# Attention output gating and normalisation: work moved from Pool to the Vector engine and split into a gate step and a norm step

A Trainium2 kernel in raw Bass, reviewed for correctness before it was run.

## The reference

~~~python
import numpy as np
import jax
import jax.numpy as jnp
def _softmax(x, axis=-1):
    return jax.nn.softmax(x, axis=axis)
def _gelu(x):
    return jax.nn.gelu(x, approximate=True)
def _silu(x):
    return jax.nn.silu(x)
def _sigmoid(x):
    return jax.nn.sigmoid(x)
def _layernorm(x, axis=-1, eps=1e-05):
    m = jnp.mean(x, axis=axis, keepdims=True)
    v = jnp.var(x, axis=axis, keepdims=True)
    return (x - m) / jnp.sqrt(v + eps)
def _scatter_add(tgt, idx, src, axis=0):
    return tgt.at[idx].add(src)
def _segment_sum(src, seg, n):
    return jax.ops.segment_sum(src, seg, n)
kernel_name = 'mk_adaln_d1_jaxref_r8_e18a4b'
def setup_inputs(seed: int=0):
    np.random.seed(seed)
    _w = jnp.asarray
    def _L0_attn_setup():
        import jax, jax.numpy as jnp
        import numpy as np
        B, L, HID = (2, 512, 256)
        H, D = (16, HID // 16)
        C = 64
        LOWR = 16
        GLN = 16.0
        EPS = 1e-05
        def _gla_forward(x, Wq, Wk, Wv, Wg1, Wg2, bg2, Wgate, norm_w, Wo):
            Bx, Lx, _ = x.shape
            NC = Lx // C
            scale = D ** (-0.5)
            def heads(y):
                return y.reshape(Bx, Lx, H, D).transpose(0, 2, 1, 3)
            q = heads(x @ Wq)
            k = heads(x @ Wk)
            v = heads(x @ Wv)
            gk = heads(jax.nn.log_sigmoid(x @ Wg1 @ Wg2 + bg2) / GLN)
            def chunked(y):
                return y.reshape(Bx, H, NC, C, D).transpose(2, 0, 1, 3, 4)
            qc, kc, vc = (chunked(q), chunked(k), chunked(v))
            Gc = jnp.cumsum(chunked(gk), axis=3)
            tril = jnp.tril(jnp.ones((C, C), bool))
            S0 = jnp.zeros((Bx, H, D, D), jnp.float32)
            def step(S, inp):
                Q, K, V, G = inp
                Gbase = G[:, :, 0]
                qg = Q * scale * jnp.exp(G)
                o_inter = jnp.einsum('bhld,bhdv->bhlv', qg, S)
                Qh = Q * jnp.exp(G - Gbase[:, :, None]) * scale
                Kh = K * jnp.exp(Gbase[:, :, None] - G)
                A = jnp.einsum('bhld,bhsd->bhls', Qh, Kh)
                A = jnp.where(tril, A, 0.0)
                o_intra = jnp.einsum('bhls,bhsv->bhlv', A, V)
                glast = G[:, :, -1]
                Ks = K * jnp.exp(glast[:, :, None] - G)
                S_new = S * jnp.exp(glast)[..., None] + jnp.einsum('bhld,bhlv->bhdv', Ks, V)
                return (S_new, o_inter + o_intra)
            S_final, o_chunks = jax.lax.scan(step, S0, (qc, kc, vc, Gc))
            o = o_chunks.transpose(1, 3, 0, 2, 4).reshape(Bx, Lx, H, D)
            o = o_chunks.transpose(1, 2, 0, 3, 4).reshape(Bx, H, Lx, D).transpose(0, 2, 1, 3)
            o = o * jax.lax.rsqrt(jnp.mean(o * o, axis=-1, keepdims=True) + EPS) * norm_w
            o = o.reshape(Bx, Lx, HID)
            g = x @ Wgate
            o = o * (g * jax.nn.sigmoid(g))
            return (o @ Wo, S_final)
        def _reference_tuple_inner(x, Wq, Wk, Wv, Wg1, Wg2, bg2, Wgate, norm_w, Wo):
            return _gla_forward(x, Wq, Wk, Wv, Wg1, Wg2, bg2, Wgate, norm_w, Wo)
        key = jax.random.key(seed)
        ks = jax.random.split(key, 10)
        s = lambda fan_in: 1.0 / np.sqrt(fan_in)
        return {'x': jax.random.normal(ks[0], (B, L, HID), jnp.float32), 'Wq': jax.random.normal(ks[1], (HID, HID), jnp.float32) * s(HID), 'Wk': jax.random.normal(ks[2], (HID, HID), jnp.float32) * s(HID), 'Wv': jax.random.normal(ks[3], (HID, HID), jnp.float32) * s(HID), 'Wg1': jax.random.normal(ks[4], (HID, LOWR), jnp.float32) * s(HID), 'Wg2': jax.random.normal(ks[5], (LOWR, HID), jnp.float32) * s(LOWR), 'bg2': jax.random.normal(ks[6], (HID,), jnp.float32) * 0.1, 'Wgate': jax.random.normal(ks[7], (HID, HID), jnp.float32) * s(HID), 'norm_w': jnp.ones((D,), jnp.float32), 'Wo': jax.random.normal(ks[8], (HID, HID), jnp.float32) * s(HID)}
    _L0_attn_in = _L0_attn_setup()
    def _L0_ffn_setup():
        import jax, jax.numpy as jnp
        import numpy as np
        B, T, C = (2, 128, 256)
        E, TOPK = (8, 2)
        F_MOE = 176
        F_SHARED = 704
        key = jax.random.key(seed)
        ks = jax.random.split(key, 9)
        s = 0.02
        return {'x': jax.random.normal(ks[0], (B, T, C), dtype=jnp.float32), 'gate_w': jax.random.normal(ks[1], (E, C), dtype=jnp.float32) * s, 'expert_fc1': jax.random.normal(ks[2], (E, F_MOE, C), dtype=jnp.float32) * s, 'expert_fc2': jax.random.normal(ks[3], (E, F_MOE, C), dtype=jnp.float32) * s, 'expert_proj': jax.random.normal(ks[4], (E, C, F_MOE), dtype=jnp.float32) * s, 'shared_fc1': jax.random.normal(ks[5], (F_SHARED, C), dtype=jnp.float32) * s, 'shared_fc2': jax.random.normal(ks[6], (F_SHARED, C), dtype=jnp.float32) * s, 'shared_proj': jax.random.normal(ks[7], (C, F_SHARED), dtype=jnp.float32) * s, 'shared_gate_w': jax.random.normal(ks[8], (1, C), dtype=jnp.float32) * s}
    _L0_ffn_in = _L0_ffn_setup()
    _L0_c = _w((lambda *s: np.random.randn(*s).astype(np.float32) * 0.05)(2, 256))
    _L0_wmod = _w((lambda *s: np.random.randn(*s).astype(np.float32) * 0.05)(256, 6 * 256) * 256 ** (-0.5))
    _d = {'L0_attn_x': _L0_attn_in['x'], 'L0_attn_Wq': _L0_attn_in['Wq'], 'L0_attn_Wk': _L0_attn_in['Wk'], 'L0_attn_Wv': _L0_attn_in['Wv'], 'L0_attn_Wg1': _L0_attn_in['Wg1'], 'L0_attn_Wg2': _L0_attn_in['Wg2'], 'L0_attn_bg2': _L0_attn_in['bg2'], 'L0_attn_Wgate': _L0_attn_in['Wgate'], 'L0_attn_norm_w': _L0_attn_in['norm_w'], 'L0_attn_Wo': _L0_attn_in['Wo'], 'L0_ffn_gate_w': _L0_ffn_in['gate_w'], 'L0_ffn_expert_fc1': _L0_ffn_in['expert_fc1'], 'L0_ffn_expert_fc2': _L0_ffn_in['expert_fc2'], 'L0_ffn_expert_proj': _L0_ffn_in['expert_proj'], 'L0_ffn_shared_fc1': _L0_ffn_in['shared_fc1'], 'L0_ffn_shared_fc2': _L0_ffn_in['shared_fc2'], 'L0_ffn_shared_proj': _L0_ffn_in['shared_proj'], 'L0_ffn_shared_gate_w': _L0_ffn_in['shared_gate_w'], 'L0_c': _L0_c, 'L0_wmod': _L0_wmod}
    _x0 = _d['L0_attn_x']
    _d['L0_attn_x'] = jax.random.normal(jax.random.fold_in(jax.random.key(seed), 1), (2, 1024, 256), dtype=_x0.dtype)
    del _x0
    return _d
def reference(L0_attn_x, L0_attn_Wq, L0_attn_Wk, L0_attn_Wv, L0_attn_Wg1, L0_attn_Wg2, L0_attn_bg2, L0_attn_Wgate, L0_attn_norm_w, L0_attn_Wo, L0_ffn_gate_w, L0_ffn_expert_fc1, L0_ffn_expert_fc2, L0_ffn_expert_proj, L0_ffn_shared_fc1, L0_ffn_shared_fc2, L0_ffn_shared_proj, L0_ffn_shared_gate_w, L0_c, L0_wmod):
    def _L0_attn_ref(x, Wq, Wk, Wv, Wg1, Wg2, bg2, Wgate, norm_w, Wo):
        import jax, jax.numpy as jnp
        import numpy as np
        B, L, HID = (2, 512, 256)
        H, D = (16, HID // 16)
        C = 64
        LOWR = 16
        GLN = 16.0
        EPS = 1e-05
        def _gla_forward(x, Wq, Wk, Wv, Wg1, Wg2, bg2, Wgate, norm_w, Wo):
            Bx, Lx, _ = x.shape
            NC = Lx // C
            scale = D ** (-0.5)
            def heads(y):
                return y.reshape(Bx, Lx, H, D).transpose(0, 2, 1, 3)
            q = heads(x @ Wq)
            k = heads(x @ Wk)
            v = heads(x @ Wv)
            gk = heads(jax.nn.log_sigmoid(x @ Wg1 @ Wg2 + bg2) / GLN)
            def chunked(y):
                return y.reshape(Bx, H, NC, C, D).transpose(2, 0, 1, 3, 4)
            qc, kc, vc = (chunked(q), chunked(k), chunked(v))
            Gc = jnp.cumsum(chunked(gk), axis=3)
            tril = jnp.tril(jnp.ones((C, C), bool))
            S0 = jnp.zeros((Bx, H, D, D), jnp.float32)
            def step(S, inp):
                Q, K, V, G = inp
                Gbase = G[:, :, 0]
                qg = Q * scale * jnp.exp(G)
                o_inter = jnp.einsum('bhld,bhdv->bhlv', qg, S)
                Qh = Q * jnp.exp(G - Gbase[:, :, None]) * scale
                Kh = K * jnp.exp(Gbase[:, :, None] - G)
                A = jnp.einsum('bhld,bhsd->bhls', Qh, Kh)
                A = jnp.where(tril, A, 0.0)
                o_intra = jnp.einsum('bhls,bhsv->bhlv', A, V)
                glast = G[:, :, -1]
                Ks = K * jnp.exp(glast[:, :, None] - G)
                S_new = S * jnp.exp(glast)[..., None] + jnp.einsum('bhld,bhlv->bhdv', Ks, V)
                return (S_new, o_inter + o_intra)
            S_final, o_chunks = jax.lax.scan(step, S0, (qc, kc, vc, Gc))
            o = o_chunks.transpose(1, 3, 0, 2, 4).reshape(Bx, Lx, H, D)
            o = o_chunks.transpose(1, 2, 0, 3, 4).reshape(Bx, H, Lx, D).transpose(0, 2, 1, 3)
            o = o * jax.lax.rsqrt(jnp.mean(o * o, axis=-1, keepdims=True) + EPS) * norm_w
            o = o.reshape(Bx, Lx, HID)
            g = x @ Wgate
            o = o * (g * jax.nn.sigmoid(g))
            return (o @ Wo, S_final)
        def _reference_tuple_inner(x, Wq, Wk, Wv, Wg1, Wg2, bg2, Wgate, norm_w, Wo):
            return _gla_forward(x, Wq, Wk, Wv, Wg1, Wg2, bg2, Wgate, norm_w, Wo)
        return _reference_tuple_inner(x, Wq, Wk, Wv, Wg1, Wg2, bg2, Wgate, norm_w, Wo)[0]
    def _L0_ffn_ref(x, gate_w, expert_fc1, expert_fc2, expert_proj, shared_fc1, shared_fc2, shared_proj, shared_gate_w):
        import jax, jax.numpy as jnp
        import numpy as np
        B, T, C = (2, 128, 256)
        E, TOPK = (8, 2)
        F_MOE = 176
        F_SHARED = 704
        b, t, c = x.shape
        xf = x.reshape(-1, c)
        n = xf.shape[0]
        router = xf @ gate_w.T
        probs = jax.nn.softmax(router.astype(jnp.float32), axis=1).astype(x.dtype)
        top_p, top_i = jax.lax.top_k(probs, TOPK)
        combine = jnp.zeros((n, E), dtype=x.dtype).at[jnp.arange(n)[:, None], top_i].set(top_p)
        h1 = jnp.einsum('nc,efc->enf', xf, expert_fc1)
        h2 = jnp.einsum('nc,efc->enf', xf, expert_fc2)
        h = jax.nn.silu(h1) * h2
        out_e = jnp.einsum('enf,ecf->enc', h, expert_proj)
        y = jnp.einsum('ne,enc->nc', combine, out_e)
        s1 = xf @ shared_fc1.T
        s2 = xf @ shared_fc2.T
        shared = jax.nn.silu(s1) * s2 @ shared_proj.T
        y = y + jax.nn.sigmoid(xf @ shared_gate_w.T) * shared
        return y.reshape(b, t, c)
    x = L0_attn_x
    mod = (_silu(L0_c) @ L0_wmod).reshape(L0_c.shape[0], 6, 1, -1)
    sa, ca, ga, sb, cb, gb = (mod[:, 0], mod[:, 1], mod[:, 2], mod[:, 3], mod[:, 4], mod[:, 5])
    ga = (2 * (ga >= 0) - 1) * jnp.maximum(jnp.abs(ga), 0.25)
    gb = (2 * (gb >= 0) - 1) * jnp.maximum(jnp.abs(gb), 0.25)
    h = _layernorm(x, axis=-1) * (1 + ca) + sa
    x = x + ga * _L0_attn_ref(h, L0_attn_Wq, L0_attn_Wk, L0_attn_Wv, L0_attn_Wg1, L0_attn_Wg2, L0_attn_bg2, L0_attn_Wgate, L0_attn_norm_w, L0_attn_Wo)
    h = _layernorm(x, axis=-1) * (1 + cb) + sb
    x = x + gb * _L0_ffn_ref(h, L0_ffn_gate_w, L0_ffn_expert_fc1, L0_ffn_expert_fc2, L0_ffn_expert_proj, L0_ffn_shared_fc1, L0_ffn_shared_fc2, L0_ffn_shared_proj, L0_ffn_shared_gate_w)
    return x
_drawn_inputs = setup_inputs
def setup_inputs(seed=0):
    import zlib
    import numpy as np
    out = dict(_drawn_inputs(seed))
    spreads = {'L0_attn_norm_w': (1.0, 0.2)}
    factors = {'L0_attn_Wg1': 3.544,
     'L0_attn_Wg2': 3.31,
     'L0_attn_bg2': 7.201,
     'L0_ffn_gate_w': 8.0,
     'L0_ffn_expert_fc1': 8.0,
     'L0_ffn_expert_fc2': 8.0,
     'L0_ffn_expert_proj': 8.0,
     'L0_ffn_shared_fc1': 8.0,
     'L0_ffn_shared_fc2': 8.0,
     'L0_ffn_shared_proj': 8.0,
     'L0_ffn_shared_gate_w': 8.0}
    for name, (base, spread) in spreads.items():
        noise = np.random.default_rng([zlib.crc32(name.encode()), seed]).standard_normal(out[name].shape)
        drawn = base * np.exp(spread * noise) if base else spread * noise
        out[name] = jnp.asarray(drawn.astype(out[name].dtype))
    for name, factor in factors.items():
        out[name] = (out[name] * factor).astype(out[name].dtype)
    return out
~~~

## The kernel before

This version passed the check below.

Parts that the change does not touch are left out, as marked.

~~~python
from contextlib import ExitStack
import concourse.bass as bass
from concourse import mybir
F32 = mybir.dt.float32
U32 = mybir.dt.uint32
I32 = mybir.dt.int32
ALU = mybir.AluOpType
ACT = mybir.ActivationFunctionType
AX_X = mybir.AxisListType.X
P = 128
BATCH, SEQ, HID = 2, 1024, 256
HEADS, HEAD = 16, 16
CHUNK = 64
LOWR = 16
GATE_NORM = 16.0
EPS = 1e-5
NE, TOPK, FE, FS = 8, 2, 176, 704
TOK = BATCH * SEQ
KC = HID // P
NTILE = TOK // P
BLK = 512
NBLK = TOK // BLK
BPB = SEQ // BLK
TPB = BLK // P
CPB = BLK // CHUNK
NPAIR = P // 32
FTS = (FS + P - 1) // P
ETILES = 39
ESLOTS = 40
EGRP = 8
EPAIRS = (ETILES + 1) // 2
# ... lines 32 to 34 left out
EPW = ODD0 + FE
XPAIRS = EGRP // 2
ESTRIDE = TOK + P
SPARE = ESLOTS - TOPK * TOK // P
XS_ROWS = NE * ESTRIDE + SPARE * P
NTH = NTILE // 2
HX = HID + 7
NOWHERE = 1 << 20
TRAIN = 8
X_TOK, X_W0, X_BATCH, X_TURN, X_DW, X_NONE, X_EXP = range(HID, HX)
NROUT = NE + 1
SCALE = HEAD ** -0.5
FTAIL = FS - (FTS - 1) * P
SH_F = [(f * P, min(P, FS - f * P)) for f in range(FTS)]
BANKS = {("G", 0): 0, ("G", 1): 1, ("V", 0): 0, ("HT", 0): 3, ("HT", 1): 1, ("K", 0): 1, ("RT", 0): 3, ("RX", 0): 3, ("K", 1): 0,
         ("Q", 0): 2, ("Q", 1): 0, ("V", 1): 1, ("KT", 0): 2, ("KT", 1): 3, ("XT", 0): 0, ("XT", 1): 1, ("WO", 0): 2,
         ("LR", 0): 3, ("WO", 1): 1, ("Z", 0): 2, ("Z", 1): 3}
MASK_ORDER = (2, 3, 0, 1)
FIRST_BANKS = {("V", 0): 4, ("K", 0): 5, ("K", 1): 2, ("Q", 0): 3}
TAIL_BANKS = {1: (3, 2), 2: (4, 5), 3: (0, 1), 4: (3, 2), 5: (4,)}
# ... lines 55 to 123 left out
SHARED_PARTS = [(kind, blk, i) for blk in range(NBLK - 1)
                for kind, n in (("U", FTS), ("D", 1)) for i in range(n)]
EARLY_UP = 1
SHARED_PARTS += [("U", NBLK - 1, f) for f in range(EARLY_UP)]
FILL_PLACES = [(4, "gates", 1), (4, "half", 1), (4, "second", 1), (4, "norm", 4), (4, "stats", 1), (4, "ln", 3),
               (4, "transposed", 2), (4, "top2", 1), (4, "scatter", len(SHARED_PARTS))]
FILL = {}
# ... lines 131 to 133 left out
UNITS = unit_order()
TURN = {key: n for n, (key, _) in enumerate(UNITS)}
BANK_OF = dict(UNITS)
LAST_IN_BANK = {key: next((k for k, w in reversed(UNITS[:n]) if w == at), None) for n, (key, at) in enumerate(UNITS)}
def free_dims(ap, dims):
    return bass.AP(ap.tensor, ap.offset, [list(ap.ap[0])] + [list(d) for d in dims])
def adaln_moe(nc, x, cT, wmod, wq, wk, wv, wg1, wg2, bg2, wgate, norm_w, wo,
              router, e_up, e_down, s_up, s_down, out):
    with ExitStack() as ctx:
        def sb(name, shape, dt=F32):
            return ctx.enter_context(nc.sbuf_tensor(name, shape, dt))
        def ps(name, shape):
            return ctx.enter_context(nc.psum_tensor(name, shape, F32))
        def sem(name):
            return ctx.enter_context(nc.semaphore(name))
        xs_dram = nc.dram_tensor("xs_sorted", (XS_ROWS, HX), F32, kind="Internal").ap()
        mod_dram = nc.dram_tensor("mod_rows", (BATCH, 4 * HID), F32, kind="Internal").ap()
        ys_dram = nc.dram_tensor("ys_tokens", (TOPK * TOK, HID), F32, kind="Internal").ap()
# ... lines 152 to 202 left out
        tmask = sb("tmask", [P, KC, CPB, 32])
        sq = sb("sq", [P, 2, 512])
        yT = sb("yT", [P, KC, BLK])
        sg = sb("sg", [P, 2, KC, BLK])
        tmp = sb("tmp", [P, 2, HID])
        rows = sb("rows", [P, BATCH, 4, HID])
        GA, SB_, CB1, GB = range(4)
        cols = sb("cols", [P, 2, KC, BATCH])
        csb = sb("csb", [P, KC, BATCH])
        csil = sb("csil", [P, KC, BATCH])
        sgn, mag = tmp[:, 0, :], tmp[:, 1, :]
        csil_b = sg[:, 1, 0, 0:KC * 32].rearrange("p (k b n) -> p k b n", k=KC, b=BATCH)
        yflat = yT[:, :, :].rearrange("p k n -> p (k n)")
        mod_raw, mod_gain = yflat[:, 0:HID], yflat[:, HID:2 * HID]
        route = er_pos[:, :, :].rearrange("p k n -> p (k n)")
# ... lines 218 to 222 left out
        pprod = [route[:, i * BLK + 320:i * BLK + 384].rearrange("p (t e) -> p t e", t=NTH) for i in range(2)]
        tge = sg[:, 1, 0, 0:ESLOTS * NE].rearrange("p (i e) -> p i e", e=NE)
        tgap = sg[:, 1, 1, 0:ESLOTS * NE].rearrange("p (i e) -> p i e", e=NE)
        wq_sb, wk_sb, wv_sb, wgate_sb, wo_sb = (sb(n, [P, KC, HID]) for n in
                                                ("wq_sb", "wk_sb", "wv_sb", "wgate_sb", "wo_sb"))
# ... lines 228 to 280 left out
        goal_u = sb("goal_u", [P, ESLOTS], U32)
        row_step, row_gain = sq[:, 0, 0:HID], sq[:, 1, :].rearrange("p (a n) -> p a n", a=2)
        yout = er_pos[:, :, :].rearrange("p a (t c) -> p a t c", t=2)
        ld_x = [sem(f"ld_x{i}") for i in range(NBLK)]
        ld_c, ld_mod, ld_wg, ld_wgate, ld_wv, ld_wk, ld_wq, ld_wo, ld_rout, ld_sh, ld_ex = (
            sem(n) for n in ("ld_c", "ld_mod", "ld_wg", "ld_wgate", "ld_wv", "ld_wk", "ld_wq",
                             "ld_wo", "ld_rout", "ld_sh", "ld_ex"))
        xs_zero = sem("xs_zero")
        ones_ready = sem("ones_ready")
        const_pool, ident_ready, zero_ready, kv_full = sem("const_pool"), sem("ident_ready"), sem("zero_ready"), sem("kv_full")
        modf_ready, mod_stored, ld_rows = sem("modf_ready"), sem("mod_stored"), sem("ld_rows")
        unit_full, modr_full, nmr_ready, ld_modr = sem("unit_full"), sem("modr_full"), sem("nmr_ready"), sem("ld_modr")
        dve_step, act_step, pool_step = sem("dve_step"), sem("act_step"), sem("pool_step")
        csil_ready, csilb_ready, modc_ready, modr_ready, rows_ready = (
            sem(n) for n in ("csil_ready", "csilb_ready", "modc_ready", "modr_ready", "rows_ready"))
        ln_var, ln_rstd = [sem("ln1_var"), sem("ln2_var")], [sem("ln1_rstd"), sem("ln2_rstd")]
        xn_ready, ht_ready, tt_ready = sem("xn_ready"), sem("ht_ready"), sem("tt_ready")
        zabs_done, zmin_done, zln_done = sem("zabs_done"), sem("zmin_done"), sem("zln_done")
        r_ready, gbase_ready = sem("r_ready"), sem("gbase_ready")
        neg_ready, pos_ready, fac_ready = sem("neg_ready"), sem("pos_ready"), sem("fac_ready")
        sg_ready, v_ready, kh_ready, qeo_ready, qf_ready = (
            sem(n) for n in ("sg_ready", "v_ready", "kh_ready", "qeo_ready", "qf_ready"))
        ktok_ready, kvin_ready, state_ready, decay_ready, tst_ready = (
            sem(n) for n in ("ktok_ready", "kvin_ready", "state_ready", "decay_ready", "tst_ready"))
        at_full, atm_ready, set_used = (sem(n) for n in ("at_full", "atm_ready", "set_used"))
        ms_full = sem("ms_full")
        sq_ready, mln_done, rms_ready, m_ready, y_ready = (
            sem(n) for n in ("sq_ready", "mln_done", "rms_ready", "m_ready", "y_ready"))
        woev_done, x1_ready, h2tok_ready, h2T_ready = (
            sem(n) for n in ("woev_done", "x1_ready", "h2tok_ready", "h2T_ready"))
        logit_ready, sge_ready, sgate_ready = sem("logit_ready"), sem("sge_ready"), sem("sgate_ready")
        silu_done, hs_ready, shev_done = sem("silu_done"), sem("hs_ready"), sem("shev_done")
        picked_ready, rank_full, rank_read, dlog_ready, pexp_ready, posu_ready, texp_ready = (
            sem(n) for n in ("picked_ready", "rank_full", "rank_read", "dlog_ready", "pexp_ready", "posu_ready",
                             "texp_ready"))
        xs_ready, ld_xt, xt_full, xT_ready, up_full, esilu_done, h_ready = (
            sem("xs_ready"), [sem(f"ld_xt{i}") for i in range(XPAIRS)], sem("xt_full"), sem("xT_ready"),
            sem("up_full"), sem("esilu_done"), sem("h_ready"))
        hTp_full, hTe_ready, down_full, y_out, ys_stored = (
            sem("hTp_full"), sem("hTe_ready"), sem("down_full"), sem("y_out"), [sem(f"ys_st{i}") for i in range(4)])
        weights_ready, row_ready, end_ready = sem("weights_ready"), sem("row_ready"), sem("end_ready")
        gain_ready, sdn_scaled = sem("gain_ready"), sem("sdn_scaled")
        rt_ready = sem("rt_ready")
        goal_ready, texp1_ready, odd_ready = sem("goal_ready"), sem("texp1_ready"), sem("odd_ready")
        ld_y = [sem(f"ld_y{i}") for i in range(NBLK)]
        comb_done, out_stored = sem("comb_done"), [sem(f"out_stored{i}") for i in range(TPB)]
        def v_rows(s, t):
            return vpad_odd[:, t] if t < 2 and s % 2 else vpad[:, t]
        def released(key):
            kind, blk, j = key
            return {
                "MODC": [(modc_ready, 2)],
                "XT": [(ht_ready, 2 * blk + j + 1)],
                "LR": [(tt_ready, blk + 1)],
                "Z": [(zabs_done, 2 * blk + j + 1), (zmin_done, 2 * blk + j + 1)],
                "G": [(sg_ready, 2 * blk + j + 1)],
                "V": [(v_ready, 2 * blk + j + 1)],
                "K": [(kh_ready, 2 * blk + j + 1)],
# ... lines 339 to 349 left out
        def bank(key):
            return (work + at_ps[2:] + at_ps[:2])[BANK_OF[key]]
        def wait_unit(eng, key):
            eng.wait_ge(unit_full, TURN[key] + 1)
        class Steps:
            def __init__(self, eng, s):
                self.eng, self.s, self.n = eng, s, 0
            def did(self, ins):
                self.n += 1
                ins.then_inc(self.s, 1)
                return self.n
            def sync(self):
                self.eng.wait_ge(self.s, self.n)
        block = ctx.enter_context(nc.Block())
        @block.sync
        def _(sp):
# ... lines 366 to 398 left out
            sp.wait_ge(modf_ready, 1)
            for b in range(BATCH):
                for w, made in enumerate((mod_gain, mod_raw, mod_raw, mod_gain)):
                    p0 = 32 * w + 16 * b
                    sp.dma_start(mod_dram[b:b + 1, w * HID:(w + 1) * HID], made[p0:p0 + 1, :]).then_inc(mod_stored, 16)
            sp.wait_ge(mod_stored, 16 * 4 * BATCH)
            for b in range(BATCH):
                sp.dma_start(rows[:, b, :, :].rearrange("p w n -> p (w n)"),
                             mod_dram[b:b + 1, :].broadcast_to([P, 4 * HID])).then_inc(ld_rows, 16)
# ... lines 408 to 453 left out
        def _(pool):
            g = nc.gpsimd
            steps = Steps(pool, pool_step)
            g.memset(ones[:, :], 1.0).then_inc(ones_ready, 1)
            g.memset(wg1_sb[:, :, :], 0.0).then_inc(zero_ready, 1)
# ... lines 459 to 492 left out
            steps.did(g.iota(iota_i[:, :], [[1, ESLOTS]], base=0, channel_multiplier=0))
            steps.did(g.iota(tok_i[:, :], [[P, NTILE]], base=-NOWHERE, channel_multiplier=1))
            steps.sync()
            steps.did(g.tensor_copy(h2tok[:, :, X_TOK], tok_i[:, :]))
            steps.did(g.memset(h2tok[:, :, X_TURN], float(TOK)))
            steps.did(g.memset(h2tok[:, :, X_NONE], 0.0))
            for b in range(BATCH):
                steps.did(g.memset(h2tok[:, b * (NTILE // BATCH):(b + 1) * (NTILE // BATCH), X_BATCH], float(b)))
            steps.sync()
            for j in range(NPAIR):
                q = slice(32 * j, 32 * j + 32)
                steps.did(g.tensor_scalar(pmask[q, :], bd16[q, 32 * j:32 * j + 32], float(HEAD), None, ALU.mult))
                steps.sync()
            g.tensor_scalar(qsel[:, :], pmask[:, :].rearrange("p (h v) -> p h v", v=HEAD)[:, :, 0], SCALE, None,
                            ALU.mult).then_inc(const_pool, 1)
            steps.did(g.memset(vpad_odd, 0.0))
            steps.sync()
            g.memset(vpad, 0.0).then_inc(zero_ready, 1)
            g.memset(atm, 0.0).then_inc(zero_ready, 1)
            steps.did(g.memset(decay[:, :, :, :], 0.0))
            steps.sync()
            def tokens_of_chunks(ap, e):
                return ap.rearrange("p g (t h l) -> p g t h l", t=TPB, h=2)[:, :, :, e, :]
            for s in range(NBLK + 1):
                def whole_queries(gr):
                    pool.wait_ge(qeo_ready, 4 * s + 2 * gr + 2)
                    g.tensor_tensor(qf[:, gr, :].rearrange("p (c l) -> p c l", c=CPB), qeo[:, gr, :, 0, :],
                                    qeo[:, gr, :, 1, :], ALU.add).then_inc(qf_ready, 1)
                if s < NBLK:
                    whole_queries(0)
                if s >= 1:
                    b = s - 1
                    for e in range(2):
                        pool.wait_ge(rms_ready, 2 * b + e + 1)
                        if e == 0:
                            pool.wait_ge(sg_ready, 2 * b + 2)
                        m = sq[:, e, :].rearrange("p (g t l) -> p g t l", g=KC, t=TPB)
                        g.tensor_tensor(m, m, tokens_of_chunks(sg[:, b % 2, :, :], e), ALU.mult).then_inc(m_ready, 1)
                if s < NBLK:
                    whole_queries(1)
                    pool.wait_ge(fac_ready, 2 * s + 2)
                    if s >= 1:
                        pool.wait_ge(state_ready, s)
                    k = steps.did(g.tensor_tensor(f_all[:, :, :], f_base[:, :, :], f_last[:, :, :], ALU.mult))
                    steps.sync()
                    for gr in range(KC):
                        g.tensor_copy(decay[:, gr, :, 1:CPB],
                                      f_all[:, gr, 1:CPB].unsqueeze(1).broadcast_to([P, 32, CPB - 1])).then_inc(decay_ready, 1)
                    steps.did(g.tensor_tensor(
                        tmask[:, :, :, :], f_base[:, :, :].unsqueeze(3).broadcast_to([P, KC, CPB, 32]),
                        free_dims(pmask[:, :], [[0, KC], [0, CPB], [1, 32]]), ALU.mult))
                    steps.sync()
                    pool.wait_ge(state_ready, s + 1)
                    first = 1 if s % BPB == 0 else 0
                    ins = g.tensor_tensor(
                        tst[:, :, 1:CPB, :], state[:, s % 2, :, :, 0:CPB - 1].rearrange("p g v c -> p g c v"),
                        tmask[:, :, 1:CPB, :], ALU.mult)
                    if not first:
                        steps.did(ins)
                        steps.sync()
                        ins = g.tensor_tensor(tst[:, :, 0, :], state[:, 1 - s % 2, :, :, CPB - 1],
                                              tmask[:, :, 0, :], ALU.mult)
                    ins.then_inc(tst_ready, 1)
                    pool.wait_ge(tst_ready, s + 1)
            g.memset(zero_row, 0.0).then_inc(zero_ready, 1)
            for hf in range(2):
                pool.wait_ge(posu_ready, hf + 1)
                pool.wait_ge(weights_ready, hf + 1)
                pool.wait_ge(h2tok_ready, NBLK // 2 * (hf + 1))
                for n in range(TOPK * NTH):
                    k, t = n // NTH, hf * NTH + n % NTH
                    sent = hf * TOPK * NTH + n
                    if sent and sent % TRAIN == 0:
                        pool.wait_ge(xs_ready, 16 * sent)
                    g.indirect_dma_start(out=xs_dram, out_offset=bass.IndirectOffsetOnAxis(ap=pos_u[:, k, t:t + 1], axis=0),
                                         in_=h2tok[:, t, :], in_offset=None).then_inc(xs_ready, 16)
            pool.wait_ge(texp1_ready, 1)
            def goals(q):
                slot = q % XPAIRS
                pool.wait_ge(ld_xt[slot], 32 * (q // XPAIRS + 1))
                if q >= XPAIRS:
                    pool.wait_ge(y_out, 2 * (q - XPAIRS) + 2)
                for u in range(2):
                    steps.did(g.tensor_scalar(second[:, slot, u:u + 1], xt[:, slot, u, X_EXP:X_EXP + 1],
# ... lines 577 to 581 left out
                g.tensor_tensor(goal[:, slot, :, :], turned[:, slot, :, :], xt[:, slot, :, X_TOK:X_BATCH + 1],
                                ALU.add).then_inc(goal_ready, 2)
                pool.wait_ge(goal_ready, 2 * q + 2)
                steps.did(g.tensor_scalar(goal_u[:, 2 * q:2 * q + 2], goal[:, slot, :, 0], float(NOWHERE), None, ALU.add))
                steps.sync()
            def put_rows(q):
                for u in range(min(2, ETILES - 2 * q)):
                    i = 2 * q + u
                    pool.wait_ge(y_out, i + 1)
                    g.indirect_dma_start(out=ys_dram, out_offset=bass.IndirectOffsetOnAxis(ap=goal_u[:, i:i + 1], axis=0),
                                         in_=yout[:, q % 2, u, :], in_offset=None, bounds_check=TOPK * TOK - 1,
                                         oob_is_err=False).then_inc(ys_stored[i % 4], 16)
# ... lines 594 to 599 left out
        def hidden(u):
            return esil[:, (u // 2) % 2, (u % 2) * ODD0:(u % 2) * ODD0 + FE]
        def silu_up(act, a, blk, f):
            m = SH_F[f][1]
            if blk >= 1 and f == 0:
                wait_unit(act, ("SD", blk - 1, 1))
            wait_unit(act, ("SA", blk, f))
            if f < FTS - 1:
                a.activation(hs[0:m, f, :], bank(("SA", blk, f))[0:m, :], ACT.Silu).then_inc(silu_done, 1)
                return
            for jj in range(2):
                ins = a.activation(hs[jj * m:(jj + 1) * m, f, 0:BLK // 2],
# ... lines 612 to 614 left out
        def _(act):
# ... lines 616 to 631 left out
            def evac_mod_rows():
                act.wait_ge(modr_full, 1)
                a.activation(mod_raw, o_ps[0][:, 0:HID], ACT.Copy).then_inc(modr_ready, 1)
            def fill(s, place, part=slice(None)):
                for kind, blk, f in FILL.get((s, place), ())[part]:
# ... lines 637 to 685 left out
            def gate_neg(s, gr):
                act.wait_ge(r_ready, 2 * s + gr + 1)
                if s >= 1 and gr == 0:
                    act.wait_ge(qeo_ready, 4 * s)
                a.activation(er_neg[:, gr, :], gk[:, gr, :], ACT.Exp, scale=-1.0 / GATE_NORM).then_inc(neg_ready, 1)
# ... lines 691 to 699 left out
            def out_squares(b):
                act.wait_ge(set_used, 2 * b + 2)
                for e in range(2):
                    if b >= 1:
                        act.wait_ge(y_ready, 2 * b)
                    a.activation(sq[:, e, :], o_ps[e][:, :], ACT.Square).then_inc(sq_ready, 1)
            def out_rms(b):
                for e in range(2):
                    act.wait_ge(ms_full, 2 * b + e + 1)
                    a.activation(sq[:, e, :], at_ps[e][:, :], ACT.Ln, bias=eps_c[:, 0:1]).then_inc(mln_done, 1)
                for e in range(2):
                    act.wait_ge(mln_done, 2 * b + e + 1)
                    a.activation(sq[:, e, :], sq[:, e, :], ACT.Exp, scale=-0.5).then_inc(rms_ready, 1)
            def weight_exps(hf):
                tl = slice(hf * NTH, (hf + 1) * NTH)
                act.wait_ge(dlog_ready, 2 * hf + 2)
                steps.did(a.activation(dlog[hf], dlog[hf], ACT.Exp))
                steps.did(a.activation(pw[:, tl, :], dtop[:, tl, :], ACT.Exp))
                steps.sync()
                a.activation(dtop[:, tl, :], dtop[:, tl, :], ACT.Copy).then_inc(pexp_ready, 1)
            act.wait_ge(modc_ready, 2)
            evac_xT(0)
            evac_low_rank(0)
            z_abs(0)
            for s in range(NBLK + 1):
                b, h = s - 1, s - 2
                if s < NBLK:
                    softplus(s)
                else:
                    rstd_of(1, h + 1, h)
                silu_tables()
                if s < NBLK:
                    if s >= 2:
                        act.wait_ge(m_ready, 2 * (s - 1))
                    for gr in range(KC):
                        wait_unit(act, ("G", s, gr))
                        a.activation(sg[:, s % 2, gr, :], bank(("G", s, gr))[:, :], ACT.Silu).then_inc(sg_ready, 1)
                fill(s, "gates")
                fills = [place for place in ("half", "second") if FILL.get((s, place))]
                if not fills:
                    exp_ln_tables()
                if s < NBLK:
                    if h >= 0:
                        rstd_of(1, h + 1, h)
                    if b < 0:
                        act.wait_ge(zero_ready, 5)
                    evac_v(s, 0)
                    gate_neg(s, 0)
                    gate_neg(s, 1)
                    if b >= 0:
                        out_squares(b)
                    if h >= 0:
                        evac_h2T(h, (0,))
                    gate_exps(s)
                else:
# ... lines 755 to 761 left out
                if s + 1 < NBLK:
                    rstd_of(0, s + 2, 0)
                if h >= 0 and s < NBLK:
                    evac_h2T(h, (1,))
                if b >= 0:
                    out_rms(b)
                if h >= 0 and s < NBLK:
                    evac_router(h)
                if s + 1 < NBLK:
# ... lines 771 to 822 left out
            def group(i0, q0, tiles=EGRP, first=False, last=False):
                act.load(ereg, texp_u[0:1, bass.ds(i0, EGRP)])
                e = [act.snap(r, min_val=0, max_val=NE - 1) for r in ereg]
                for u in range(tiles):
                    expert_silu(i0 + u, u)
                    if u % 2:
                        if first and u < 4:
                            copy_odd_rows(u // 2, e[u])
                        else:
                            odd_rows(q0 + u // 2, u // 2, e[u])
                    if not (last and u + 2 >= tiles):
                        evac_rows(i0 + u + 2, u)
            group(0, 0, first=True)
# ... lines 836 to 919 left out
        def _(dve):
# ... lines 921 to 944 left out
            dve.wait_ge(csil_ready, 1)
            v.tensor_copy(csil_b[:, :, :, :], csil[:, :, :].unsqueeze(3).broadcast_to([P, KC, BATCH, 16])).then_inc(csilb_ready, 1)
            ln_rows(0, 1, xn, 0, xn_ready)
            steps.sync()
            wait_unit(dve, ("MODC", 0, 0))
            modc = bank(("MODC", 0, 0))[:, 0:4 * BATCH].rearrange("p (w k b) -> p w k b", w=2, k=KC)
            v.tensor_copy(cols[:, 0, :, :], modc[:, 0, :, :]).then_inc(modc_ready, 1)
            v.tensor_scalar(cols[:, 1, :, :], modc[:, 1, :, :], 1.0, None, ALU.add).then_inc(modc_ready, 1)
# ... lines 953 to 971 left out
            def mult_up(blk, f):
                m = SH_F[f][1]
                dve.wait_ge(silu_done, FTS * blk + f + 1)
                if f < FTS - 1:
                    wait_unit(dve, ("SB", blk, f))
                    v.tensor_tensor(hs[:, f, :], bank(("SB", blk, f))[:, :], hs[:, f, :], ALU.mult).then_inc(hs_ready, 1)
                    return
                for jj in range(2):
                    h = hs[jj * m:(jj + 1) * m, f, 0:BLK // 2]
                    ins = v.tensor_tensor(h, bank(("SA", blk, f))[m:2 * m, jj * (BLK // 2):(jj + 1) * (BLK // 2)], h, ALU.mult)
                ins.then_inc(hs_ready, 1)
            def scale_sdn():
                wait_unit(dve, ("SD", NBLK - 2, 1))
                steps.sync()
                v.tensor_tensor(sdn_sb[:, :, :], sdn_sb[:, :, :],
                                rows[:, BATCH - 1, GB, :].unsqueeze(1).broadcast_to([P, FTS, HID]),
                                ALU.mult).then_inc(sdn_scaled, 1)
            def add_scaled_down(jj):
# ... lines 990 to 1014 left out
            def fill(s, place, part=slice(None)):
                for kind, blk, i in FILL.get((s, place), ())[part]:
                    if kind == "U":
                        mult_up(blk, i)
                    else:
                        add_down(blk, 0)
                        add_down(blk, 1)
            def evac_logits(b):
                tl = slice(b * TPB, (b + 1) * TPB)
                wait_unit(dve, ("RX", b, 0))
# ... lines 1025 to 1054 left out
                v.tensor_copy(gbase[:, gr, :], starts).then_inc(gbase_ready, 1)
                dve.wait_ge(gbase_ready, 2 * s + gr + 1)
                steps.did(v.memset(starts, 0.0))
                steps.sync()
                v.tensor_tensor_scan(gk[:, gr, :], resets[:, :], gk[:, gr, :], 0.0,
                                     ALU.mult, ALU.add).then_inc(r_ready, 1)
            def mask_scores(n):
                if n >= 2:
                    dve.wait_ge(set_used, n - 1)
                for j in MASK_ORDER:
                    dve.wait_ge(at_full, NPAIR * n + j + 1)
                    v.copy_predicated(atm[:, n % 2, j, :], causal[:, :, :].bitcast(U32).rearrange("p r l -> p (r l)"),
                                      at_ps[j][:, :]).then_inc(atm_ready, 1)
            def h2_rows(b):
                ln_rows(1, b + 1, xn2, b * TPB, None)
                steps.sync()
                ht = h2tok[:, b * TPB:(b + 1) * TPB, 0:HID]
                bc = [rows[:, b // BPB, w, :].unsqueeze(1).broadcast_to([P, TPB, HID]) for w in (CB1, SB_)]
                steps.did(v.tensor_tensor(xn2[:, :, :], xn2[:, :, :], bc[0], ALU.mult))
                steps.sync()
                v.tensor_tensor(ht, xn2[:, :, :], bc[1], ALU.add).then_inc(h2tok_ready, 1)
            def gated_out(b):
                if b == 0:
                    dve.wait_ge(ld_rows, 16 * BATCH)
                for e in range(2):
                    dve.wait_ge(m_ready, 2 * b + e + 1)
                    ov = o_ps[e][:, :].rearrange("p (g t l) -> p g t l", g=KC, t=TPB)
                    yv = yT[:, :, :].rearrange("p g (t h l) -> p g t h l", t=TPB, h=2)[:, :, :, e, :]
                    v.tensor_tensor(yv, ov, sq[:, e, :].rearrange("p (g t l) -> p g t l", g=KC, t=TPB),
                                    ALU.mult).then_inc(y_ready, 1)
            def add_out(b, jj):
                wait_unit(dve, ("WO", b, jj))
                steps.sync()
                ga2 = rows[:, b // BPB, GA, :].unsqueeze(1).broadcast_to([P, 2, HID])
                v.tensor_tensor(tmp[:, :, :], bank(("WO", b, jj))[:, :].rearrange("p (t c) -> p t c", t=2), ga2,
                                ALU.mult).then_inc(woev_done, 1)
                dve.wait_ge(woev_done, 2 * b + jj + 1)
                xv = x_sb[:, b * TPB + 2 * jj:b * TPB + 2 * jj + 2, :]
                steps.did(v.tensor_tensor(xv, xv, tmp[:, :, :], ALU.add))
                steps.sync()
            def next_state(s):
                dve.wait_ge(fac_ready, 2 * s + 2)
                if s >= 1:
                    steps.sync()
                kv_v = kv_in[:, :, :, :].rearrange("p g v (t h) -> p g t h v", h=2)
                for e in range(2):
                    dve.wait_ge(kv_full, 2 * s + e + 1)
                    fl = f_last[:, :, :].rearrange("p g (t h) -> p g t h", h=2)[:, :, :, e]
                    v.tensor_tensor(kv_v[:, :, :, e, :], at_ps[e][:, 0:256].rearrange("p (g t v) -> p g t v", g=KC, t=TPB),
                                    fl.unsqueeze(3).broadcast_to([P, KC, TPB, 32]), ALU.mult).then_inc(kvin_ready, 1)
# ... lines 1105 to 1120 left out
            for s in range(NBLK + 1):
# ... lines 1122 to 1139 left out
                    steps.did(v.tensor_scalar(ebase[:, :], iota_f[:, 0:NE], float(ESTRIDE), None, ALU.mult))
                    pick_experts(dve, v, steps, 0)
                fill(s, "second")
                if s < NBLK:
                    log_gate(s, 1)
                if h >= 0 and s == NBLK:
                    evac_logits(h)
                    top_two(h)
                    wait_unit(dve, ("RK", 0, 0))
                    copy_ranks(dve, v, 0, bank(("RK", 0, 0)))
                if s == NBLK:
                    positions(dve, v, steps, 0)
                    token_weights(dve, v, steps, 0)
                if s + 1 < NBLK:
                    dve.wait_ge(ld_x[s + 1], 16)
                    ln_stats(0, (s + 1) * TPB)
                if s < NBLK:
                    for gr in range(KC):
                        wait_unit(dve, ("K", s, gr))
                        dve.wait_ge(neg_ready, 2 * s + gr + 1)
                        v.tensor_tensor(kh[:, gr, :], bank(("K", s, gr))[:, :], er_neg[:, gr, :], ALU.mult).then_inc(kh_ready, 1)
                fill(s, "norm", slice(0, -1))
                if s + 1 < NBLK:
                    dve.wait_ge(ln_rstd[0], s + 2)
                    v.scalar_tensor_tensor(out=nmr[:, 0, :], in0=mv[:, 0, :, 0], scalar=-1.0, in1=rstd[:, 0, :],
                                           op0=ALU.mult, op1=ALU.mult).then_inc(nmr_ready, 1)
                if s < NBLK:
                    for gr in range(KC):
                        wait_unit(dve, ("Q", s, gr))
                        dve.wait_ge(pos_ready, 2 * s + gr + 1)
                        for h_ in range(2):
                            v.scalar_tensor_tensor(
                                out=qeo[:, gr, :, h_, :], in0=bank(("Q", s, gr))[:, :].rearrange("p (c l) -> p c l", c=CPB),
                                scalar=qsel[:, h_:h_ + 1], in1=er_pos[:, gr, :].rearrange("p (c l) -> p c l", c=CPB),
                                op0=ALU.mult, op1=ALU.mult).then_inc(qeo_ready, 1)
                if h >= 0 and s < NBLK:
                    evac_logits(h)
                if s == NBLK:
                    sgate_of(h)
                if b >= 0:
                    gated_out(b)
                    if h >= 0 and s < NBLK:
                        top_two(h)
                        sgate_of(h)
                    fill(s, "norm", slice(-1, None))
                    add_out(b, 0)
                else:
                    finish_mod_rows()
                if s < NBLK:
                    next_state(s)
                if s + 1 < NBLK:
                    z_min(s + 1)
                if b >= 0:
                    add_out(b, 1)
                else:
                    scale_wo()
            ln_stats(1, (NBLK - 1) * TPB)
            fill(NBLK, "stats")
            h2_rows(NBLK - 1)
            fill(NBLK, "ln")
            fill(NBLK, "transposed")
            evac_logits(NBLK - 1)
            top_two(NBLK - 1)
            sgate_of(NBLK - 1)
# ... lines 1204 to 1214 left out
            def evac_hT(q, w):
                dve.wait_ge(hTp_full, q + 1)
                v.tensor_copy(hTe[:, w % 2, :], o_ps[w % 2][:, 0:3 * P]).then_inc(hTe_ready, 1)
            def row_gains(i, u):
                if not isinstance(i, int) or i:
# ... lines 1220 to 1234 left out
            def group(i0, q0, tiles=EGRP, first=False):
                for u in range(0, tiles, 2):
# ... lines 1237 to 1242 left out
                    for t in range(2):
# ... lines 1244 to 1246 left out
                        elif not first:
                            y_slot_free(i0 - EGRP, EGRP - 2 + t)
                            evac_y(i0 - EGRP, q0 - XPAIRS, EGRP - 2 + t)
            dve.wait_ge(y_ready, 2 * NBLK)
            steps.did(v.tensor_tensor(row_step, rows[:, 1, GB, :], rows[:, 0, GB, :], ALU.subtract))
            steps.sync()
# ... lines 1253 to 1280 left out
        def shared_up(pe, t_, begin, blk, f, kinds=("SA", "SB")):
            if blk == 0 and f == 0:
                pe.wait_ge(ld_sh, 16 * (2 * KC + 3))
            f0, m = SH_F[f]
            if f == FTS - 1:
# ... lines 1286 to 1289 left out
                ins.then_inc(unit_full, 1)
                return
            for kind in kinds:
                w = ("SA", "SB").index(kind)
# ... lines 1294 to 1326 left out
        def _(pe):
# ... lines 1328 to 1480 left out
            def mean_squares(b):
                for e in range(2):
                    pe.wait_ge(sq_ready, 2 * b + e + 1)
                    t_.matmul(at_ps[e][:, :], bd16[:, :], sq[:, e, :], start=True, stop=True).then_inc(ms_full, 1)
            def key_rows(s):
                for gr in range(KC):
# ... lines 1487 to 1491 left out
            def project_out(b, jj):
                if b == 0:
                    pe.wait_ge(rows_ready, 1)
                pe.wait_ge(y_ready, 2 * b + 2)
                o = begin(("WO", b, jj))
                for t in range(2):
# ... lines 1498 to 1502 left out
            def key_values(s, e):
                if e == 0:
                    pe.wait_ge(ktok_ready, 2 * s + 2)
                    pe.wait_ge(v_ready, 2 * s + 2)
                    if s >= 1:
                        pe.wait_ge(mln_done, 2 * s)
                ks = slice(CHUNK * e, CHUNK * (e + 1))
                for gr in range(KC):
# ... lines 1511 to 1530 left out
            for s in range(NBLK + 1):
# ... lines 1532 to 1545 left out
                if b >= 0:
                    pe.wait_ge(qf_ready, 2 * b + 2)
                    pe.wait_ge(tst_ready, b + 1)
                    if b >= 1:
                        pe.wait_ge(y_ready, 2 * b)
                    else:
                        pe.wait_ge(modr_ready, 1)
# ... lines 1553 to 1701 left out
            fill(NBLK, "scatter", slice(-EARLY_UP - 1, -EARLY_UP))
            pe.wait_ge(mln_done, 2 * NBLK)
            pe.wait_ge(rank_read, 4)
            rows_T(0, 0)
# ... lines 1706 to 1721 left out
def kernel(**inputs):
# ... lines 1723 to 1741 left out
    for name, a in arrays.items():
        a = np.ascontiguousarray(a)
        data[f"in_{name}"] = a
        args[name] = nc.dram_tensor(f"in_{name}", a.shape, mybir.dt.from_np(a.dtype), kind="ExternalInput").ap()
    out = nc.dram_tensor("out_rows", (TOK, HID), F32, kind="ExternalOutput").ap()
# ... lines 1747 to 1750 left out
~~~

## The change

The silu gate used to be multiplied into the RMS factor on Pool, and the Vector engine then multiplied that product into the attention output. Now the Vector engine does both multiplies. `gated_out` forms `yT = o_ps * sg` as soon as the squares are taken, before the RMS factor exists, and `normed_out` scales `yT` in place by `sq`. Pool drops out of the chain from RMS factor to output projection, and the Vector engine uses time in which it would otherwise wait for ScalarE. `og_ready` replaces `m_ready`, and `evac_logits` moves behind the norm step.

~~~diff
--- before.py
+++ after.py
@@ -303,10 +303,10 @@
         ktok_ready, kvin_ready, state_ready, decay_ready, tst_ready = (
             sem(n) for n in ("ktok_ready", "kvin_ready", "state_ready", "decay_ready", "tst_ready"))
         at_full, atm_ready, set_used = (sem(n) for n in ("at_full", "atm_ready", "set_used"))
         ms_full = sem("ms_full")
-        sq_ready, mln_done, rms_ready, m_ready, y_ready = (
-            sem(n) for n in ("sq_ready", "mln_done", "rms_ready", "m_ready", "y_ready"))
+        sq_ready, mln_done, rms_ready, og_ready, y_ready = (
+            sem(n) for n in ("sq_ready", "mln_done", "rms_ready", "og_ready", "y_ready"))
         woev_done, x1_ready, h2tok_ready, h2T_ready = (
             sem(n) for n in ("woev_done", "x1_ready", "h2tok_ready", "h2T_ready"))
         logit_ready, sge_ready, sgate_ready = sem("logit_ready"), sem("sge_ready"), sem("sgate_ready")
         silu_done, hs_ready, shev_done = sem("silu_done"), sem("hs_ready"), sem("shev_done")
@@ -510,27 +510,16 @@
             g.memset(vpad, 0.0).then_inc(zero_ready, 1)
             g.memset(atm, 0.0).then_inc(zero_ready, 1)
             steps.did(g.memset(decay[:, :, :, :], 0.0))
             steps.sync()
-            def tokens_of_chunks(ap, e):
-                return ap.rearrange("p g (t h l) -> p g t h l", t=TPB, h=2)[:, :, :, e, :]
             for s in range(NBLK + 1):
                 def whole_queries(gr):
                     pool.wait_ge(qeo_ready, 4 * s + 2 * gr + 2)
                     g.tensor_tensor(qf[:, gr, :].rearrange("p (c l) -> p c l", c=CPB), qeo[:, gr, :, 0, :],
                                     qeo[:, gr, :, 1, :], ALU.add).then_inc(qf_ready, 1)
                 if s < NBLK:
-                    whole_queries(0)
-                if s >= 1:
-                    b = s - 1
-                    for e in range(2):
-                        pool.wait_ge(rms_ready, 2 * b + e + 1)
-                        if e == 0:
-                            pool.wait_ge(sg_ready, 2 * b + 2)
-                        m = sq[:, e, :].rearrange("p (g t l) -> p g t l", g=KC, t=TPB)
-                        g.tensor_tensor(m, m, tokens_of_chunks(sg[:, b % 2, :, :], e), ALU.mult).then_inc(m_ready, 1)
-                if s < NBLK:
-                    whole_queries(1)
+                    for gr in range(KC):
+                        whole_queries(gr)
                     pool.wait_ge(fac_ready, 2 * s + 2)
                     if s >= 1:
                         pool.wait_ge(state_ready, s)
                     k = steps.did(g.tensor_tensor(f_all[:, :, :], f_base[:, :, :], f_last[:, :, :], ALU.mult))
@@ -729,9 +718,9 @@
                     rstd_of(1, h + 1, h)
                 silu_tables()
                 if s < NBLK:
                     if s >= 2:
-                        act.wait_ge(m_ready, 2 * (s - 1))
+                        act.wait_ge(og_ready, 2 * (s - 1))
                     for gr in range(KC):
                         wait_unit(act, ("G", s, gr))
                         a.activation(sg[:, s % 2, gr, :], bank(("G", s, gr))[:, :], ACT.Silu).then_inc(sg_ready, 1)
                 fill(s, "gates")
@@ -1072,16 +1061,27 @@
                 bc = [rows[:, b // BPB, w, :].unsqueeze(1).broadcast_to([P, TPB, HID]) for w in (CB1, SB_)]
                 steps.did(v.tensor_tensor(xn2[:, :, :], xn2[:, :, :], bc[0], ALU.mult))
                 steps.sync()
                 v.tensor_tensor(ht, xn2[:, :, :], bc[1], ALU.add).then_inc(h2tok_ready, 1)
+            def tokens_of_chunks(ap, e):
+                return ap.rearrange("p g (t h l) -> p g t h l", t=TPB, h=2)[:, :, :, e, :]
+            def y_half(e):
+                return tokens_of_chunks(yT[:, :, :], e)
             def gated_out(b):
+                if b == 0:
+                    dve.wait_ge(mod_stored, 16 * 4 * BATCH)
+                dve.wait_ge(sg_ready, 2 * b + 2)
+                for e in range(2):
+                    dve.wait_ge(sq_ready, 2 * b + e + 1)
+                    v.tensor_tensor(y_half(e), o_ps[e][:, :].rearrange("p (g t l) -> p g t l", g=KC, t=TPB),
+                                    tokens_of_chunks(sg[:, b % 2, :, :], e), ALU.mult).then_inc(og_ready, 1)
+            def normed_out(b):
                 if b == 0:
                     dve.wait_ge(ld_rows, 16 * BATCH)
                 for e in range(2):
-                    dve.wait_ge(m_ready, 2 * b + e + 1)
-                    ov = o_ps[e][:, :].rearrange("p (g t l) -> p g t l", g=KC, t=TPB)
-                    yv = yT[:, :, :].rearrange("p g (t h l) -> p g t h l", t=TPB, h=2)[:, :, :, e, :]
-                    v.tensor_tensor(yv, ov, sq[:, e, :].rearrange("p (g t l) -> p g t l", g=KC, t=TPB),
+                    dve.wait_ge(og_ready, 2 * b + e + 1)
+                    dve.wait_ge(rms_ready, 2 * b + e + 1)
+                    v.tensor_tensor(y_half(e), y_half(e), sq[:, e, :].rearrange("p (g t l) -> p g t l", g=KC, t=TPB),
                                     ALU.mult).then_inc(y_ready, 1)
             def add_out(b, jj):
                 wait_unit(dve, ("WO", b, jj))
                 steps.sync()
@@ -1157,8 +1157,10 @@
                     for gr in range(KC):
                         wait_unit(dve, ("K", s, gr))
                         dve.wait_ge(neg_ready, 2 * s + gr + 1)
                         v.tensor_tensor(kh[:, gr, :], bank(("K", s, gr))[:, :], er_neg[:, gr, :], ALU.mult).then_inc(kh_ready, 1)
+                if b >= 0:
+                    gated_out(b)
                 fill(s, "norm", slice(0, -1))
                 if s + 1 < NBLK:
                     dve.wait_ge(ln_rstd[0], s + 2)
                     v.scalar_tensor_tensor(out=nmr[:, 0, :], in0=mv[:, 0, :, 0], scalar=-1.0, in1=rstd[:, 0, :],
@@ -1171,15 +1173,14 @@
                             v.scalar_tensor_tensor(
                                 out=qeo[:, gr, :, h_, :], in0=bank(("Q", s, gr))[:, :].rearrange("p (c l) -> p c l", c=CPB),
                                 scalar=qsel[:, h_:h_ + 1], in1=er_pos[:, gr, :].rearrange("p (c l) -> p c l", c=CPB),
                                 op0=ALU.mult, op1=ALU.mult).then_inc(qeo_ready, 1)
-                if h >= 0 and s < NBLK:
-                    evac_logits(h)
                 if s == NBLK:
                     sgate_of(h)
                 if b >= 0:
-                    gated_out(b)
+                    normed_out(b)
                     if h >= 0 and s < NBLK:
+                        evac_logits(h)
                         top_two(h)
                         sgate_of(h)
                     fill(s, "norm", slice(-1, None))
                     add_out(b, 0)
~~~

## The check

The check is the build for the chip, then a run in the instruction-level simulator with its race detector on. The run must end, and the outputs must be finite and agree with the reference within bounds. The ways it can end:

A. it passes
B. a data race: two accesses to the same memory (SBUF, PSUM or DRAM) that nothing orders, a PSUM bank conflict among them
C. a semaphore race: a wait that different increments can meet, or an increment or clear that is not ordered with a wait and can change what the wait sees
D. deadlock or hang: instructions wait on each other for ever, whether the build finds the cycle, the simulator stops, or the run times out
E. NaN or inf turns up in an output or on the way
F. wrong values: finite, but they differ from the reference by more than the check allows
G. a read of memory that was never written or still holds another tile's data, or an access out of bounds
H. the build refuses the kernel: no space, an operand or instruction that the hardware rules do not allow, or a check of the builder such as low-precision accumulation
I. the chip stops the program with an error

## The review, before the run

**yT reuse.** `gated_out(b)` now writes `yT` earlier in the trip. PE reads `yT` in `project_out(b-1, jj)`. In the previous trip the Vector engine waited for both `WO` units through `wait_unit(dve, ("WO", b, jj))` in `add_out`, so those reads are over. For b = 0, `yT` also holds `mod_raw` and `mod_gain`, which SP stores to DRAM. The new `dve.wait_ge(mod_stored, 16 * 4 * BATCH)` needs 128, and eight stores of 16 give exactly 128. `ld_rows` is still awaited before `rows` is used.

**o_ps.** ScalarE's `Square` reads `o_ps[e]`. The Vector engine reads it only after `sq_ready` 2b+e+1, so those two reads of one bank do not meet. ScalarE may then be on `o_ps[1]` while the Vector engine is on `o_ps[0]`, which are different banks. PE rewrites `o_ps` after `y_ready` 2b, which follows both new steps.

**sq.** PE reads it before `ms_full`, and ScalarE overwrites it with Ln and Exp. `normed_out` waits for `rms_ready` 2b+e+1. The next `out_squares` waits for `y_ready` 2b. The in-place multiply waits for `og_ready` on its own engine, so the read-after-write is closed.

**sg.** At trip s, ScalarE rewrites `sg[:, s%2]`, last read by block s-2. That read ends at og count 2(s-2)+2 = 2(s-1), which is the awaited value. `tge` and `tgap` share `sg[:, 1]`; the Vector engine waits for `og_ready` 8 in `normed_out(3)`, so tail writes that follow it are ordered.

**Deadlock from the earlier wait.** `gated_out(b)` now precedes the `Q` evacuation. For s = 1 and 2 the next Vector wait was already `ln_rstd[0]` s+2. ScalarE raises that after `out_squares(b)`, so no new edge appears. Trip 3 lacks that wait but has the same PE and ScalarE structure in the parts shown.

At s = 4 the wait moves ahead of three `mult_up` parts, f = 3 to 5. Their banks are (1,2), (3,0) and (1). The earlier parts f1 on (0,1) and f2 on (0,1) are consumed in fills before `gated_out`, so PE should reach `set_used` 8 without f3 to f5.

**evac_logits after normed_out.** `evac_router(h)` follows `out_rms(b)` on ScalarE. If `RX`, as it appears, is made from what `evac_router` writes, it cannot be full before `rms_ready` for b, and the new order adds no cycle.

**Order that Pool used to supply.** Pool no longer waits for `rms_ready`, which had implied that PE was done with block b.
- `tst` is still safe. Pool waits for `state_ready` s+1, which the Vector engine raises after `normed_out(b)`.
- `qf` and `qeo` are covered by `pos_ready`, which ScalarE raises after its `set_used` wait.
- `f_base` and `f_last` are covered by `tst_ready`, then `set_used`, before the next `gate_exps`.
- `state` is covered the same way.

**Least trusted place.** At s = 4 Pool's trip is now empty, so `g.memset(zero_row, 0.0)` can run before PE finishes block 3's output. `zero_row` is passed unsliced, as views such as `vpad_odd` and `atm` seem to be, and its host is not shown. A Pool scratch such as `tmask` is safe because of the final `tst_ready` wait, and `decay` or `kv_in` is safe after `state_ready` 4. A host that PE reads in trip 4, such as `tst`, `qf` or `kh`, would be a race. The placement on Pool right after its own loop favours a Pool-owned host.

**Shapes and numerics.** Both operands are [P, 2, 4, 64] per half, with the same indexing as before. Only the order of two fp32 multiplies changes. One input is PSUM in the first step and none in the second, and all start at partition 0. No `m_ready` remains in the lines shown.

Chances: A 72%, B 13%, C 2%, D 7%, E 1%, F 2%, G 1%, H 2%, I 0%.
Forecast: A.

## The result

The version passed the check. It also gave the right result on a Trainium2 chip.

## An earlier try

An earlier version of this change failed with a data race:

~~~text
PsumBankConflict: PSUM bank conflict (core 0): DVE READ(o_even) and the earlier Activation READ(o_even) both use PSUM bank 6, partitions 0-31, and nothing orders them: the earlier instruction is Activation instruction #45 and engine DVE is only synchronized with Activation instructions through #44. Two engines may not access one 2048-byte PSUM bank within the same 32-partition quadrant at the same time, reads included and whether or not their bytes overlap (here partitions 0-127 on Activation and 0-127 on DVE): the bank is one single-ported RAM per partition and the hardware does not arbitrate. On trn2 the NEFF runs to completion and NRT reports TRAINIUM_NC_ERROR_TYPE_PSUM_COLLISION (NRT_EXEC_COMPLETED_WITH_ERR, code 1004), a colliding read can return corrupted data and a colliding Activation or DVE write is mostly dropped; measured for every pairing of a PE write, an Activation read or write and a DVE read or write in one block, clean across quadrants and across banks. Order the two with a semaphore wait, or put them on different banks. (neuron-cc's scheduler fences such pairs, in a pass concourse does not run; Tile serializes the accesses to each PSUM bank.)
[cut]
~~~

From that version to this one:

~~~diff
--- before.py
+++ after.py
@@ -1061,21 +1061,23 @@
                 bc = [rows[:, b // BPB, w, :].unsqueeze(1).broadcast_to([P, TPB, HID]) for w in (CB1, SB_)]
                 steps.did(v.tensor_tensor(xn2[:, :, :], xn2[:, :, :], bc[0], ALU.mult))
                 steps.sync()
                 v.tensor_tensor(ht, xn2[:, :, :], bc[1], ALU.add).then_inc(h2tok_ready, 1)
             def tokens_of_chunks(ap, e):
                 return ap.rearrange("p g (t h l) -> p g t h l", t=TPB, h=2)[:, :, :, e, :]
             def y_half(e):
                 return tokens_of_chunks(yT[:, :, :], e)
             def gated_out(b):
-                dve.wait_ge(set_used, 2 * b + 2)
+                if b == 0:
+                    dve.wait_ge(mod_stored, 16 * 4 * BATCH)
                 dve.wait_ge(sg_ready, 2 * b + 2)
                 for e in range(2):
+                    dve.wait_ge(sq_ready, 2 * b + e + 1)
                     v.tensor_tensor(y_half(e), o_ps[e][:, :].rearrange("p (g t l) -> p g t l", g=KC, t=TPB),
                                     tokens_of_chunks(sg[:, b % 2, :, :], e), ALU.mult).then_inc(og_ready, 1)
             def normed_out(b):
                 if b == 0:
                     dve.wait_ge(ld_rows, 16 * BATCH)
                 for e in range(2):
                     dve.wait_ge(og_ready, 2 * b + e + 1)
                     dve.wait_ge(rms_ready, 2 * b + e + 1)
                     v.tensor_tensor(y_half(e), y_half(e), sq[:, e, :].rearrange("p (g t l) -> p g t l", g=KC, t=TPB),
~~~

## Why

**`o_ps`, two readers of one bank.** The earlier try decides this place. There, `gated_out` began with `dve.wait_ge(set_used, 2 * b + 2)`. ScalarE's `out_squares(b)` waits for the same value, `act.wait_ge(set_used, 2 * b + 2)`, and then reads `o_ps[e]`. Both engines were released by the same PE increment, and nothing ordered one reader against the other. The tool reported `DVE READ(o_even) and the earlier Activation READ(o_even) both use PSUM bank 6`.

The other printed ScalarE read of `o_ps[0]`, in `evac_mod_rows`, is not a likely partner. PE waits for `modr_ready` before block 0's output, so `set_used` already covered that read.

This version waits for `dve.wait_ge(sq_ready, 2 * b + e + 1)`. The Square on `o_ps[e]` raises it on completion, twice per block, so the values are 2b+1 and 2b+2. ScalarE reached that Square only after `set_used`, so PE's writes are ordered as well, through ScalarE. In the other direction, the next Square and PE's next writes wait for `y_ready` 2b. That value comes from `normed_out`, which follows the gate step.

**`yT` at block 0.** `mod_raw` and `mod_gain` are views of `yT`, and SP stores them to DRAM. `gated_out(0)` writes `yT` before the `ld_rows` wait that used to cover this. `dve.wait_ge(mod_stored, 16 * 4 * BATCH)` asks for 128, which is eight stores of 16. The earlier try lacked this line too, but its printed report names only the PSUM conflict. What happens with `sq_ready` added and `mod_stored` left out was not run.

**`yT` at later blocks.** PE reads it for `WO` of block b-1. The Vector engine waited for both of those units in `add_out(b - 1, 0)` and `add_out(b - 1, 1)`, one trip before `gated_out(b)`.

**`yT` in place.** `normed_out` reads what the Vector engine has just written. `dve.wait_ge(og_ready, 2 * b + e + 1)` orders it. The Trainium skill, "VectorE: DVE Perf Modes", says the pipeline drain alone does not make such a read safe. Dropping that wait was not run.

**`sg`.** At trip s ScalarE overwrites the half that block s-2 used. `og_ready` rises by two per block, so block s-2 ends at 2(s-1), the value in `act.wait_ge(og_ready, 2 * (s - 1))`. A smaller count would not by itself wait for the last read of that half (not run; other waits not printed may order it too).

**`sq`.** PE's `mean_squares` reads come before `ms_full`. Ln overwrites `sq` and Exp works on it in place after that, and `normed_out` waits for `rms_ready` 2b+e+1. The next Square into `sq` waits for `y_ready`.

**Order of waits.** In trips 1 and 2 the next Vector wait was already `ln_rstd[0]`, which ScalarE computes after `out_squares(b)`. The earlier wait therefore adds no cycle there. `evac_logits(h)` still runs in the same trips, because h ≥ 0 implies b ≥ 0.

**Numerics.** Two fp32 multiplies change order, with the same indexing.

**Not settled.** The printed lines do not show which buffer hosts `zero_row`, which Pool may now clear sooner. The pass shows no race there but not the reason. Whether moving `evac_logits` was needed was not run on its own.

## On a chip

The chip run also gave the right result, so little is left open for this version on that chip. A run that ends without an error would not alone prove the ordering: the Trainium skill, "PSUM — Partial Sum Buffer", says colliding reads can return wrong data near the edge of the overlap even without the error being raised. Nothing shown says how the earlier try behaved on a chip, or whether the change saves time.

## The review in hindsight

The forecast was right. The step that decided it is "The Vector engine reads it only after `sq_ready` 2b+e+1, so those two reads of one bank do not meet." That is exactly the pair the earlier try left unordered, and the review treated two reads as a conflict to be closed. It also counted the eight stores behind the new `mod_stored` wait.

One step is weaker than it needed to be: "Trip 3 lacks that wait but has the same PE and ScalarE structure in the parts shown." That argues by likeness. The `Q` evacuation waits for `pos_ready`, and the review says elsewhere that ScalarE raises it "after its `set_used` wait". If it is raised in `gate_exps`, which follows `out_squares(b)` in the ScalarE trip, the same argument as for trips 1 and 2 closes trip 3.

The place of least trust, `zero_row`, was a fair doubt, because its host is among the lines left out. The pass shows no race there.

## What to carry to other kernels

When a step moves to an engine that reads a PSUM bank another engine also reads, find every reader and writer of that bank. A wait on the producer orders the write before both readers but leaves the readers free to meet; on trn2 reads of one bank and quadrant by two engines at the same time collide. Check that one reader waits for the other's completion, that the other itself waited for the producer, and that the next write and the next read of the bank by another engine wait for both. When a write moves earlier, also check the waits it used to stand behind, including those that covered an aliased buffer.
